# Layer-norm normalisation moved to GpSimd with deeper statistics buffering, an early ScalarE activation, and reordered per-step work on ScalarE, VectorE and TensorE

A Trainium2 kernel in raw Bass, reviewed for correctness before it was run.

## The reference

~~~python
import numpy as np
import jax
import jax.numpy as jnp
def _softmax(x, axis=-1):
    return jax.nn.softmax(x, axis=axis)
def _gelu(x):
    return jax.nn.gelu(x, approximate=True)
def _silu(x):
    return jax.nn.silu(x)
def _sigmoid(x):
    return jax.nn.sigmoid(x)
def _layernorm(x, axis=-1, eps=1e-05):
    m = jnp.mean(x, axis=axis, keepdims=True)
    v = jnp.var(x, axis=axis, keepdims=True)
    return (x - m) / jnp.sqrt(v + eps)
def _scatter_add(tgt, idx, src, axis=0):
    return tgt.at[idx].add(src)
def _segment_sum(src, seg, n):
    return jax.ops.segment_sum(src, seg, n)
kernel_name = 'mk_adj_preln_d1_adj_r2_3937d6'
def setup_inputs(seed: int=0):
    np.random.seed(seed)
    _w = jnp.asarray
    def _rec_inputs():
        import jax
        import jax.numpy as jnp
        _gk = jax.random.key(seed)
        x = 7.22e-05 + 1 * jax.random.normal(jax.random.fold_in(_gk, 1), (8, 2048, 128), jnp.float32)
        _a = jax.random.bernoulli(jax.random.fold_in(_gk, 2), 0.000976562, (2048, 2048))
        _a = jnp.logical_or(_a, jnp.swapaxes(_a, -1, -2))
        _a = jnp.logical_or(_a, jnp.eye(2048, dtype=bool))
        _af = _a.astype(jnp.float32)
        _af = _af * jax.random.uniform(jax.random.fold_in(_gk, 3), (2048, 2048), jnp.float32, 0.05, 0.119748)
        adj = _af
        return (x, adj)
    x, adj = _rec_inputs()
    def _L0_gnn_setup():
        import jax, jax.numpy as jnp
        import numpy as np
        B, N, F_IN, F_OUT = (8, 2048, 128, 128)
        key = jax.random.key(seed)
        k1, k2, k3 = jax.random.split(key, 3)
        H = jax.random.normal(k1, (B, N, F_IN), dtype=jnp.float32)
        W = jax.random.normal(k2, (F_IN, F_OUT), dtype=jnp.float32) * (1.0 / np.sqrt(F_IN))
        A = jax.random.normal(k3, (N, N), dtype=jnp.float32) * (1.414 * np.sqrt(2.0 / (N + N)))
        return {'H': H, 'W': W, 'A': A}
    _L0_gnn_all = _L0_gnn_setup()
    _L0_gnn_in = {k: v for k, v in _L0_gnn_all.items() if k in ('W',)}
    del _L0_gnn_all
    return {'x': x, 'adj': adj, 'L0_gnn_W': _L0_gnn_in['W']}
def reference(x, adj, L0_gnn_W):
    import jax
    import jax.numpy as jnp
    def _L0_gnn_ref(H, W, A):
        import jax, jax.numpy as jnp
        import numpy as np
        B, N, F_IN, F_OUT = (8, 2048, 128, 128)
        HW = jnp.einsum('bnf,fo->bno', H, W)
        A_norm = jax.nn.relu((A + A.T) * 0.5)
        D = jnp.sum(A_norm, axis=1)
        D_safe = jnp.where(D > 0, D, 1.0)
        d_inv_sqrt = jnp.where(D > 0, D_safe ** (-0.5), 0.0)
        DAD = d_inv_sqrt[:, None] * A_norm * d_inv_sqrt[None, :]
        L_norm = jnp.eye(N, dtype=H.dtype) - DAD
        out = jnp.einsum('nm,bmo->bno', L_norm, HW)
        return jax.nn.relu(out)
    h = jnp.maximum(_layernorm(x, axis=-1), 0.0)
    x = x + _L0_gnn_ref(h, L0_gnn_W, adj)
    return x
_drawn_inputs = setup_inputs
def setup_inputs(seed=0):
    import zlib
    import numpy as np
    out = dict(_drawn_inputs(seed))
    spreads = {}
    factors = {}
    for name, (base, spread) in spreads.items():
        noise = np.random.default_rng([zlib.crc32(name.encode()), seed]).standard_normal(out[name].shape)
        drawn = base * np.exp(spread * noise) if base else spread * noise
        out[name] = jnp.asarray(drawn.astype(out[name].dtype))
    for name, factor in factors.items():
        out[name] = (out[name] * factor).astype(out[name].dtype)
    return out
~~~

## The kernel before

This version passed the check below.

~~~python
from contextlib import ExitStack
import concourse.bass as bass
from concourse import mybir
from concourse.alu_op_type import AluOpType as ALU
F32 = mybir.dt.float32
F16 = mybir.dt.float16
U32 = mybir.dt.uint32
ACT = mybir.ActivationFunctionType
AX_X = mybir.AxisListType.X
P = 128
GRP = 4
WIDE = GRP * P
EPS = 1e-5
L_SCALE = 2.0 ** 14
H_SCALE = 2.0 ** 10
X_EARLY = 8
X_RING = 3
LN_OPS = 6
TMP_SLOTS = 2
LEAD = 3
def gnn_layer(nc, x, adj, w, out):
    B, N, F = x.shape
    T = N // P
    G = T // GRP
    HALVES = B // GRP
    STEPS = G * T
    assert (HALVES, F, w.shape[1]) == (2, P, P)
    jobs = []
    for n in range(T):
        for g in range(n // GRP):
            jobs.append(("pair", n, g))
        if n % GRP == GRP - 1:
            jobs += [("diag", n // GRP, 0), ("diag", n // GRP, 1)]
    jobs_of_row = [[j for j, job in enumerate(jobs)
                    if (job[1] if job[0] == "pair" else job[1] * GRP + GRP - 1) == n] for n in range(T)]
    relu_units = []
    for n in range(T):
        grp = n // GRP
        for j in jobs_of_row[n]:
            kind, a, b = jobs[j]
            if kind == "pair":
                relu_units.append((n, n, b, 2 * j + 1))
                if n % GRP == GRP - 1:
                    relu_units += [(n, GRP * b + i, grp, 2 * j + 2) for i in range(GRP)]
            else:
                relu_units += [(n, GRP * a + 2 * b + i, a, 2 * j + 1 + i) for i in range(2)]
    x_slot = [i // 2 for i in range(X_EARLY)]
    x_slot += [T + i for i in range(T - X_EARLY)]
    x_slot += [2 * T + (STEPS - T) * i // T for i in range(T)]
    drow_slot = [T] + [T + T * g - LEAD - 2 for g in range(1, G)]
    x_at = {}
    for u, slot in enumerate(x_slot):
        x_at.setdefault(slot, []).append(u)
    turned = []
    for slot in range(T + STEPS):
        turned += [("x", u) for u in x_at.get(slot, [])] + [("drow", g) for g in range(G) if drow_slot[g] == slot]
    turn_no = {job: i for i, job in enumerate(turned)}
    x_v = x.rearrange("(h b) (t p) f -> h t p b f", b=GRP, p=P)
    out_v = out.rearrange("(h b) (t p) f -> h t p b f", b=GRP, p=P)
    adj_v = adj.rearrange("(t p) m -> t p m", p=P)
    with ExitStack() as ctx:
        def sb(name, shape, dt=F32):
            return ctx.enter_context(nc.sbuf_tensor(name, shape, dt))
        def sem(name):
            return ctx.enter_context(nc.semaphore(name))
        S = sb("S", [P, T, N])
        L16 = S[:].bitcast(F16)
        hw_hi = sb("hw_hi", [P, HALVES, T, WIDE], F16)
        hw_lo = sb("hw_lo", [P, HALVES, T, WIDE], F16)
        x_ring = sb("x_ring", [P, X_RING, WIDE])
        hT = sb("hT", [P, 2, WIDE])
        tmp = sb("tmp", [P, TMP_SLOTS, WIDE])
        drow = sb("drow", [P, WIDE])
        sums = sb("sums", [P, GRP, WIDE])
        res = sb("res", [P, 2, WIDE])
        ident = sb("ident", [P, P])
        w_sb = sb("w_sb", [P, P])
        svec = sb("svec", [P, P])
        stats = sb("stats", [P, 2, GRP, 6])
        mv = sb("mv", [P, 2, GRP, 2])
        lnt = sb("lnt", [P, 2, 4, GRP])
        mhalf = sb("mhalf", [P, GRP])
        deg_part = sb("deg_part", [P, T, G])
        deg = sb("deg", [P, 6, T])
        dcol = sb("dcol", [P, T])
        ndcol = sb("ndcol", [P, T])
        ones, w_abs, w_raw, w_inv = (res[:, 0, i * P:(i + 1) * P] for i in range(4))
        w_sum = res[:, 1, 0:P]
        ps = ctx.enter_context(nc.psum_tensor("ps", [P, 8, WIDE], F32))
        early = [half16[:, 1].rearrange("p t w -> p (t w)").bitcast(F32) for half16 in (hw_hi, hw_lo)]
        def x_buf(u, b0=0, b1=GRP):
            if u < T:
                k = u % (T // 2)
                return early[u // (T // 2)][:, k * WIDE + b0 * P:k * WIDE + b1 * P]
            return x_ring[:, (u - T) % X_RING, b0 * P:b1 * P]
        adj_in = [sem(f"adj_in{n}") for n in range(T)]
        w_in = sem("w_in")
        x_early_in = [sem(f"x_early_in{u}") for u in range(T)]
        x_ring_in = [sem(f"x_ring_in{s}") for s in range(X_RING)]
        sums_in = [sem(f"sums_in{s}") for s in range(GRP)]
        out_done = [sem(f"out_done{s}") for s in range(GRP)]
        ident_zero = sem("ident_zero")
        ident_ready = sem("ident_ready")
        w_chain = sem("w_chain")
        w_summed = sem("w_summed")
        a_turned = sem("a_turned")
        a_added = sem("a_added")
        unit_relu = sem("unit_relu")
        deg_chain = sem("deg_chain")
        deg_safe = sem("deg_safe")
        deg_root = sem("deg_root")
        d_ready = sem("d_ready")
        stats_raw = sem("stats_raw")
        stats_ready = sem("stats_ready")
        ln_chain = sem("ln_chain")
        scale_ready = sem("scale_ready")
        xn_ready = sem("xn_ready")
        t_turned = sem("t_turned")
        t_taken = sem("t_taken")
        hw_done = sem("hw_done")
        hw_hi_ready = sem("hw_hi_ready")
        hw_lo_ready = sem("hw_lo_ready")
        l_diag = sem("l_diag")
        l_scaled = sem("l_scaled")
        l_hi_ready = sem("l_hi_ready")
        l_lo_ready = sem("l_lo_ready")
        prod_done = sem("prod_done")
        prod_taken = sem("prod_taken")
        sum_ready = sem("sum_ready")
        def load_x(queue, u):
            done = x_early_in[u] if u < T else x_ring_in[(u - T) % X_RING]
            queue.dma_start(x_buf(u).rearrange("p (b f) -> p b f", b=GRP), x_v[u // T, u % T]).then_inc(done, 16)
        block = ctx.enter_context(nc.Block())
        @block.sync
        def _(sp):
            load_x(sp, 0)
            sp.dma_start(w_raw, w).then_inc(w_in, 16)
            for u in range(1, X_EARLY):
                load_x(sp, u)
            for n in range(T):
                sp.dma_start(S[:, n, :], adj_v[n]).then_inc(adj_in[n], 16)
            for u in range(X_EARLY, T + X_RING):
                load_x(sp, u)
            for half in range(HALVES):
                for g in range(G):
                    first = GRP * (half * G + g)
                    for nb in range(GRP):
                        if first:
                            sp.wait_ge(out_done[nb], 4 * first)
                        sp.dma_start(sums[:, nb, :].rearrange("p (b f) -> p b f", b=GRP),
                                     x_v[half, GRP * g + nb]).then_inc(sums_in[nb], 16)
                    for nb in range(GRP):
                        sp.wait_ge(sum_ready, first + nb + 1)
                        sp.dma_start(out_v[half, GRP * g + nb],
                                     sums[:, nb, :].rearrange("p (b f) -> p b f", b=GRP)).then_inc(out_done[nb], 16)
            for nb in range(GRP):
                sp.wait_ge(out_done[nb], 16 * HALVES * G)
        @block.gpsimd
        def _(pool):
            nc.gpsimd.memset(ident[:], 0.0).then_inc(ident_zero, 1)
            nc.gpsimd.memset(mhalf[:], -0.5).then_inc(ident_zero, 1)
            pool.wait_ge(ident_zero, 2)
            nc.gpsimd.affine_select(out=ident[:], in_=ident[:], compare_op=ALU.not_equal, fill=1.0, base=0,
                                    pattern=[[-1, P]], channel_multiplier=1).then_inc(ident_ready, 1)
            for u in range(HALVES * T):
                neg_mean, v, y, t = (lnt[:, u % 2, i, :] for i in range(4))
                at = LN_OPS * u
                pool.wait_ge(stats_ready, u + 1)
                if u >= 2:
                    pool.wait_ge(xn_ready, u - 1)
                nc.gpsimd.tensor_scalar(v, mv[:, u % 2, :, 1], 1.0, EPS, ALU.mult, ALU.add).then_inc(ln_chain, 1)
                nc.gpsimd.tensor_scalar(neg_mean, mv[:, u % 2, :, 0], -1.0, 0.0, ALU.mult,
                                        ALU.add).then_inc(ln_chain, 1)
                pool.wait_ge(ln_chain, at + 1)
                nc.gpsimd.tensor_tensor(y, v, mhalf[:], ALU.pow).then_inc(ln_chain, 1)
                pool.wait_ge(ln_chain, at + 3)
                nc.gpsimd.tensor_tensor(t, v, y, ALU.mult).then_inc(ln_chain, 1)
                pool.wait_ge(ln_chain, at + 4)
                nc.gpsimd.tensor_tensor(t, t, y, ALU.mult).then_inc(ln_chain, 1)
                pool.wait_ge(ln_chain, at + 5)
                nc.gpsimd.tensor_scalar(t, t, -0.5, 1.5, ALU.mult, ALU.add).then_inc(ln_chain, 1)
                pool.wait_ge(ln_chain, at + 6)
                nc.gpsimd.tensor_tensor(y, y, t, ALU.mult).then_inc(scale_ready, 1)
        @block.scalar
        def _(act):
            def take_hT(u):
                act.wait_ge(t_turned, turn_no[("x", u)] + 1)
                if u >= 2:
                    act.wait_ge(hw_done, u - 1)
                nc.scalar.activation(hT[:, u % 2, :], ps[:, 4 + turn_no[("x", u)] % 2, :],
                                     ACT.Relu).then_inc(t_taken, 1)
                if T <= u < HALVES * T - X_RING:
                    load_x(act, u + X_RING)
            def take_drow(g):
                act.wait_ge(t_turned, turn_no[("drow", g)] + 1)
                if g:
                    act.wait_ge(l_scaled, T * g)
                nc.scalar.activation(drow[:], ps[:, 4 + turn_no[("drow", g)] % 2, :], ACT.Copy).then_inc(t_taken, 1)
            def split_hw_hi(u):
                act.wait_ge(hw_done, u + 1)
                nc.scalar.activation(hw_hi[:, u // T, u % T, :], ps[:, 6 + u % 2, :],
                                     ACT.Copy).then_inc(hw_hi_ready, 1)
            def split_l_hi(t):
                g, mt = t // T, t % T
                act.wait_ge(l_scaled, t + 1)
                nc.scalar.activation(L16[:, mt, 2 * g * WIDE:(2 * g + 1) * WIDE], tmp[:, t % TMP_SLOTS, :],
                                     ACT.Copy).then_inc(l_hi_ready, 1)
            def x_work(slot):
                for u in x_at.get(slot - 1, []):
                    split_hw_hi(u)
                for u in x_at.get(slot, []):
                    take_hT(u)
            for slot in range(T):
                for row, mt, g, adds in relu_units:
                    if row == slot:
                        act.wait_ge(a_added, adds)
                        piece = S[:, mt, g * WIDE:(g + 1) * WIDE]
                        nc.scalar.activation(piece, piece, ACT.Relu,
                                             accum_out=deg_part[:, mt, g:g + 1]).then_inc(unit_relu, 1)
                x_work(slot)
            act.wait_ge(deg_safe, 1)
            nc.scalar.activation(deg[:, 3, :], deg[:, 2, :], ACT.Sqrt).then_inc(deg_root, 1)
            for tau in range(STEPS):
                x_work(T + tau)
                for g in range(G):
                    if drow_slot[g] == T + tau:
                        take_drow(g)
                if tau == 0:
                    for t in range(LEAD):
                        split_l_hi(t)
                if tau + LEAD < STEPS:
                    split_l_hi(tau + LEAD)
            for u in x_at.get(T + STEPS - 1, []):
                split_hw_hi(u)
        @block.vector
        def _(dve):
            def statistics(u):
                if u < T:
                    dve.wait_ge(x_early_in[u], 16)
                else:
                    dve.wait_ge(x_ring_in[(u - T) % X_RING], 16 * ((u - T) // X_RING + 1))
                if u >= 2:
                    dve.wait_ge(scale_ready, u - 1)
                for b in range(GRP):
                    nc.vector.bn_stats(stats[:, u % 2, b, :], x_buf(u, b, b + 1)).then_inc(stats_raw, 1)
                for b in range(GRP):
                    dve.wait_ge(stats_raw, GRP * u + b + 1)
                    last = nc.vector.bn_aggr(mv[:, u % 2, b, :], stats[:, u % 2, b, :])
                last.then_inc(stats_ready, 1)
            def normalise(u):
                dve.wait_ge(scale_ready, u + 1)
                for b in range(GRP):
                    xs = x_buf(u, b, b + 1)
                    last = nc.vector.tensor_scalar(xs, xs, lnt[:, u % 2, 0, b:b + 1], lnt[:, u % 2, 2, b:b + 1],
                                                   ALU.add, ALU.mult)
                last.then_inc(xn_ready, 1)
            def split_hw_lo(u):
                dve.wait_ge(hw_hi_ready, u + 1)
                nc.vector.tensor_tensor(hw_lo[:, u // T, u % T, :], ps[:, 6 + u % 2, :],
                                        hw_hi[:, u // T, u % T, :], ALU.subtract).then_inc(hw_lo_ready, 1)
            def x_work(slot):
                for u in x_at.get(slot - 1, []):
                    split_hw_lo(u)
                for u in x_at.get(slot + 1, []):
                    normalise(u)
                for u in x_at.get(slot + 2, []):
                    statistics(u)
            def add_transposed(j):
                kind, a, b = jobs[j]
                bank = 2 * (j % 2)
                dve.wait_ge(a_turned, j + 1 if kind == "pair" else j + 2 - b)
                if kind == "pair":
                    row = S[:, a, b * WIDE:(b + 1) * WIDE]
                    col = S[:, GRP * b:GRP * (b + 1), a * P:(a + 1) * P]
                    nc.vector.tensor_tensor(row, ps[:, bank, :], row, ALU.add).then_inc(a_added, 1)
                    nc.vector.tensor_tensor(col, ps[:, bank + 1, :].rearrange("p (k c) -> p k c", k=GRP), col,
                                            ALU.add).then_inc(a_added, 1)
                else:
                    for i in range(2):
                        row = S[:, GRP * a + 2 * b + i, a * WIDE:(a + 1) * WIDE]
                        nc.vector.tensor_tensor(row, ps[:, bank + i, :], row, ALU.add).then_inc(a_added, 1)
            def scale_l(t):
                g, mt = t // T, t % T
                buf = tmp[:, t % TMP_SLOTS, :]
                if mt == 0:
                    dve.wait_ge(t_taken, turn_no[("drow", g)] + 1)
                if t >= TMP_SLOTS:
                    dve.wait_ge(l_lo_ready, t - TMP_SLOTS + 1)
                ins = nc.vector.scalar_tensor_tensor(buf, S[:, mt, g * WIDE:(g + 1) * WIDE], ndcol[:, mt:mt + 1],
                                                     drow[:], ALU.mult, ALU.mult)
                if mt // GRP == g:
                    ins.then_inc(l_diag, 1)
                    dve.wait_ge(l_diag, mt + 1)
                    d = buf[:, (mt % GRP) * P:(mt % GRP + 1) * P]
                    ins = nc.vector.scalar_tensor_tensor(d, ident[:], L_SCALE, d, ALU.mult, ALU.add)
                ins.then_inc(l_scaled, 1)
            def split_l_lo(t):
                g, mt = t // T, t % T
                dve.wait_ge(l_hi_ready, t + 1)
                nc.vector.tensor_tensor(L16[:, mt, (2 * g + 1) * WIDE:(2 * g + 2) * WIDE], tmp[:, t % TMP_SLOTS, :],
                                        L16[:, mt, 2 * g * WIDE:(2 * g + 1) * WIDE],
                                        ALU.subtract).then_inc(l_lo_ready, 1)
            def take_product(e):
                dve.wait_ge(prod_done, e + 1)
                if e >= 2:
                    dve.wait_ge(sum_ready, e - 1)
                nc.vector.scalar_tensor_tensor(
                    res[:, e % 2, :].rearrange("p (b f) -> p b f", b=GRP),
                    ps[:, e % GRP, :].rearrange("p (b f) -> p b f", b=GRP), 0.0,
                    svec[:].unsqueeze(1).to_broadcast([P, GRP, P]), ALU.max, ALU.mult).then_inc(prod_taken, 1)
            def add_x(e):
                dve.wait_ge(prod_taken, e + 1)
                dve.wait_ge(sums_in[e % GRP], 16 * (e // GRP + 1))
                nc.vector.tensor_tensor(sums[:, e % GRP, :], res[:, e % 2, :], sums[:, e % GRP, :],
                                        ALU.add).then_inc(sum_ready, 1)
            def finish_group(first):
                take_product(first)
                for nb in range(1, GRP):
                    take_product(first + nb)
                    add_x(first + nb - 1)
                add_x(first + GRP - 1)
            nc.vector.memset(ones, 1.0).then_inc(w_chain, 1)
            dve.wait_ge(w_in, 16)
            nc.vector.scalar_tensor_tensor(w_abs, w_raw, -1.0, w_raw, ALU.mult, ALU.max).then_inc(w_chain, 1)
            for slot in (0, 1):
                for u in x_at[slot]:
                    statistics(u)
                    if slot == 0:
                        normalise(u)
            dve.wait_ge(w_summed, 1)
            nc.vector.tensor_scalar(w_sum, ps[:, 6, 0:P], 1e-30, None, ALU.max).then_inc(w_chain, 1)
            dve.wait_ge(w_chain, 3)
            nc.vector.tensor_scalar(w_sum.bitcast(U32), w_sum.bitcast(U32), 0x7F800000, None,
                                    ALU.bitwise_and).then_inc(w_chain, 1)
            dve.wait_ge(w_chain, 4)
            nc.vector.reciprocal(w_inv, w_sum).then_inc(w_chain, 1)
            nc.vector.tensor_scalar(svec[:], w_sum, 1.0 / (L_SCALE * H_SCALE), None, ALU.mult)
            dve.wait_ge(w_chain, 5)
            nc.vector.scalar_tensor_tensor(w_sb[:], w_raw, H_SCALE, w_inv, ALU.mult, ALU.mult).then_inc(w_chain, 1)
            for slot in range(T):
                for j in jobs_of_row[slot]:
                    add_transposed(j)
                x_work(slot)
            D, none, safe, root, y, t = (deg[:, i, :] for i in range(6))
            dve.wait_ge(unit_relu, len(relu_units))
            nc.vector.reduce_sum(D, deg_part[:], AX_X).then_inc(deg_chain, 1)
            dve.wait_ge(deg_chain, 1)
            nc.vector.tensor_scalar(none, D, 0.0, None, ALU.is_le).then_inc(deg_chain, 1)
            dve.wait_ge(deg_chain, 2)
            nc.vector.tensor_tensor(safe, D, none, ALU.add).then_inc(deg_safe, 1)
            dve.wait_ge(deg_root, 1)
            nc.vector.reciprocal(y, root).then_inc(deg_chain, 1)
            dve.wait_ge(deg_chain, 3)
            nc.vector.tensor_tensor(t, safe, y, ALU.mult).then_inc(deg_chain, 1)
            dve.wait_ge(deg_chain, 4)
            nc.vector.tensor_tensor(t, t, y, ALU.mult).then_inc(deg_chain, 1)
            dve.wait_ge(deg_chain, 5)
            nc.vector.tensor_scalar(t, t, -0.5, 1.5, ALU.mult, ALU.add).then_inc(deg_chain, 1)
            nc.vector.tensor_scalar(none, D, 0.0, None, ALU.is_gt).then_inc(deg_chain, 1)
            dve.wait_ge(deg_chain, 6)
            nc.vector.tensor_tensor(y, y, t, ALU.mult).then_inc(deg_chain, 1)
            dve.wait_ge(deg_chain, 8)
            nc.vector.tensor_tensor(dcol[:], y, none, ALU.mult).then_inc(d_ready, 1)
            nc.vector.scalar_tensor_tensor(ndcol[:], y, -L_SCALE, none, ALU.mult, ALU.mult).then_inc(deg_chain, 1)
            dve.wait_ge(deg_chain, 9)
            for tau in range(STEPS):
                if tau == 0:
                    x_work(T)
                    scale_l(0)
                    for t in range(LEAD):
                        scale_l(t + 1)
                        split_l_lo(t)
                elif tau % T == 0:
                    finish_group(GRP * (tau // T - 1))
                if tau + LEAD + 1 < STEPS:
                    scale_l(tau + LEAD + 1)
                if tau + LEAD < STEPS:
                    split_l_lo(tau + LEAD)
                if tau:
                    x_work(T + tau)
            for u in x_at.get(T + STEPS - 1, []):
                split_hw_lo(u)
            for first in range(GRP * (G - 1), GRP * G * HALVES, GRP):
                finish_group(first)
        @block.tensor
        def _(pe):
            pe.wait_ge(w_chain, 2)
            nc.tensor.matmul(ps[:, 6, 0:P], ones, w_abs, start=True, stop=True).then_inc(w_summed, 1)
            pe.wait_ge(ident_ready, 1)
            def turn_adj(j):
                kind, a, b = jobs[j]
                bank = 2 * (j % 2)
                if j >= 2:
                    pe.wait_ge(a_added, 2 * (j - 1))
                for i in range(GRP if kind == "pair" else 2):
                    if kind == "pair":
                        nc.tensor.transpose(ps[:, bank, i * P:(i + 1) * P],
                                            S[:, GRP * b + i, a * P:(a + 1) * P], ident[:])
                        last = nc.tensor.transpose(ps[:, bank + 1, i * P:(i + 1) * P],
                                                   S[:, a, (GRP * b + i) * P:(GRP * b + i + 1) * P], ident[:])
                    else:
                        r = GRP * a + 2 * b + i
                        for k in range(GRP):
                            last = nc.tensor.transpose(ps[:, bank + i, k * P:(k + 1) * P],
                                                       S[:, GRP * a + k, r * P:(r + 1) * P], ident[:])
                last.then_inc(a_turned, 1)
            def turn(job):
                i = turn_no[job]
                if i >= 2:
                    pe.wait_ge(t_taken, i - 1)
                for k in range(GRP):
                    if job[0] == "x":
                        src = x_buf(job[1], k, k + 1)
                    else:
                        src = dcol[:, GRP * job[1] + k:GRP * job[1] + k + 1].to_broadcast([P, P])
                    last = nc.tensor.transpose(ps[:, 4 + i % 2, k * P:(k + 1) * P], src, ident[:])
                last.then_inc(t_turned, 1)
            def multiply_w(u):
                pe.wait_ge(t_taken, turn_no[("x", u)] + 1)
                if u == 0:
                    pe.wait_ge(w_chain, 6)
                if u >= 2:
                    pe.wait_ge(hw_lo_ready, u - 1)
                for b in range(GRP):
                    last = nc.tensor.matmul(ps[:, 6 + u % 2, b * P:(b + 1) * P], hT[:, u % 2, b * P:(b + 1) * P],
                                            w_sb[:], start=True, stop=True)
                last.then_inc(hw_done, 1)
            def x_work(slot):
                for u in x_at.get(slot - 1, []):
                    multiply_w(u)
                for u in x_at.get(slot, []):
                    pe.wait_ge(xn_ready, u + 1)
                    turn(("x", u))
            rows_in = 0
            for slot in range(T):
                if jobs_of_row[slot]:
                    for n in range(rows_in, slot + 1):
                        pe.wait_ge(adj_in[n], 16)
                    rows_in = slot + 1
                for j in jobs_of_row[slot]:
                    turn_adj(j)
                x_work(slot)
            def products(g, half, mt, taken):
                for nb in range(GRP):
                    if mt == 0 and taken is not None:
                        pe.wait_ge(prod_taken, taken + nb + 1)
                    acc = ps[:, nb, :]
                    hi, lo = (L16[:, mt, bass.ds(g * (2 * WIDE) + part * WIDE + nb * P, P)] for part in (0, 1))
                    nc.tensor.matmul(acc, hi, hw_hi[:, half, mt, :], start=(mt == 0), stop=False)
                    nc.tensor.matmul(acc, hi, hw_lo[:, half, mt, :], start=False, stop=False)
                    last = nc.tensor.matmul(acc, lo, hw_hi[:, half, mt, :], start=False, stop=(mt == T - 1))
                    if mt == T - 1:
                        last.then_inc(prod_done, 1)
            for tau in range(STEPS):
                g, mt = tau // T, tau % T
                x_work(T + tau)
                for gg in range(G):
                    if drow_slot[gg] == T + tau:
                        if gg == 0:
                            pe.wait_ge(d_ready, 1)
                        turn(("drow", gg))
                pe.wait_ge(l_lo_ready, tau + 1)
                if g == 0:
                    pe.wait_ge(hw_lo_ready, mt + 1)
                products(g, 0, mt, GRP * (g - 1) if g else None)
            for u in x_at.get(T + STEPS - 1, []):
                multiply_w(u)
            pe.wait_ge(hw_lo_ready, HALVES * T)
            with pe.Fori(0, G) as g:
                for mt in range(T):
                    products(g, 1, mt, g * GRP + GRP * (G - 1))
_INS = ["x", "adj", "L0_gnn_W"]
def kernel(**inputs):
    import numpy as _np
    import concourse.bacc as _bacc
    from concourse import mybir as _mybir
    from concourse.bass_utils import run_bass_kernel_spmd as _run
    nc = _bacc.Bacc("TRN2", target_bir_lowering=False, num_devices=1, dynamic_dma_scratch_size=1024)
    arrays, args = {}, []
    for name in _INS:
        a = _np.ascontiguousarray(inputs[name])
        arrays[f"in_{name}_dram"] = a
        args.append(nc.dram_tensor(f"in_{name}_dram", a.shape, _mybir.dt.from_np(a.dtype), kind="ExternalInput").ap())
    x = arrays["in_x_dram"]
    out = nc.dram_tensor("out_0_dram", x.shape, _mybir.dt.from_np(x.dtype), kind="ExternalOutput").ap()
    gnn_layer(nc, *args, out)
    r = _run(nc, [arrays], core_ids=[0])
    return r.results[0]["out_0_dram"]
~~~

## The change

The change takes the layer-norm normalisation off VectorE. GpSimd already computes the negated mean and inverse root, so it now also applies them in place to the x tile and signals `xn_ready` itself. `mv` grows to eight slots so that VectorE can run statistics three slots ahead. ScalarE issues a small `Square` at the start to bring in its activation table early, and each step serves the `drow` turn and the L splits before the x work so that the product pipeline is fed first.

~~~diff
--- before.py
+++ after.py
@@ -14,9 +14,11 @@
 L_SCALE = 2.0 ** 14
 H_SCALE = 2.0 ** 10
 X_EARLY = 8
 X_RING = 3
-LN_OPS = 6
+LN_SLOTS = 8
+STATS_LEAD = 3
+LN_OPS = 7
 TMP_SLOTS = 2
 LEAD = 3
 def gnn_layer(nc, x, adj, w, out):
     B, N, F = x.shape
@@ -52,9 +54,9 @@
     for u, slot in enumerate(x_slot):
         x_at.setdefault(slot, []).append(u)
     turned = []
     for slot in range(T + STEPS):
-        turned += [("x", u) for u in x_at.get(slot, [])] + [("drow", g) for g in range(G) if drow_slot[g] == slot]
+        turned += [("drow", g) for g in range(G) if drow_slot[g] == slot] + [("x", u) for u in x_at.get(slot, [])]
     turn_no = {job: i for i, job in enumerate(turned)}
     x_v = x.rearrange("(h b) (t p) f -> h t p b f", b=GRP, p=P)
     out_v = out.rearrange("(h b) (t p) f -> h t p b f", b=GRP, p=P)
     adj_v = adj.rearrange("(t p) m -> t p m", p=P)
@@ -76,9 +78,9 @@
         ident = sb("ident", [P, P])
         w_sb = sb("w_sb", [P, P])
         svec = sb("svec", [P, P])
         stats = sb("stats", [P, 2, GRP, 6])
-        mv = sb("mv", [P, 2, GRP, 2])
+        mv = sb("mv", [P, LN_SLOTS, GRP, 2])
         lnt = sb("lnt", [P, 2, 4, GRP])
         mhalf = sb("mhalf", [P, GRP])
         deg_part = sb("deg_part", [P, T, G])
         deg = sb("deg", [P, 6, T])
@@ -112,9 +114,8 @@
         d_ready = sem("d_ready")
         stats_raw = sem("stats_raw")
         stats_ready = sem("stats_ready")
         ln_chain = sem("ln_chain")
-        scale_ready = sem("scale_ready")
         xn_ready = sem("xn_ready")
         t_turned = sem("t_turned")
         t_taken = sem("t_taken")
         hw_done = sem("hw_done")
@@ -165,12 +166,10 @@
             for u in range(HALVES * T):
                 neg_mean, v, y, t = (lnt[:, u % 2, i, :] for i in range(4))
                 at = LN_OPS * u
                 pool.wait_ge(stats_ready, u + 1)
-                if u >= 2:
-                    pool.wait_ge(xn_ready, u - 1)
-                nc.gpsimd.tensor_scalar(v, mv[:, u % 2, :, 1], 1.0, EPS, ALU.mult, ALU.add).then_inc(ln_chain, 1)
-                nc.gpsimd.tensor_scalar(neg_mean, mv[:, u % 2, :, 0], -1.0, 0.0, ALU.mult,
+                nc.gpsimd.tensor_scalar(v, mv[:, u % LN_SLOTS, :, 1], 1.0, EPS, ALU.mult, ALU.add).then_inc(ln_chain, 1)
+                nc.gpsimd.tensor_scalar(neg_mean, mv[:, u % LN_SLOTS, :, 0], -1.0, 0.0, ALU.mult,
                                         ALU.add).then_inc(ln_chain, 1)
                 pool.wait_ge(ln_chain, at + 1)
                 nc.gpsimd.tensor_tensor(y, v, mhalf[:], ALU.pow).then_inc(ln_chain, 1)
                 pool.wait_ge(ln_chain, at + 3)
@@ -179,9 +178,14 @@
                 nc.gpsimd.tensor_tensor(t, t, y, ALU.mult).then_inc(ln_chain, 1)
                 pool.wait_ge(ln_chain, at + 5)
                 nc.gpsimd.tensor_scalar(t, t, -0.5, 1.5, ALU.mult, ALU.add).then_inc(ln_chain, 1)
                 pool.wait_ge(ln_chain, at + 6)
-                nc.gpsimd.tensor_tensor(y, y, t, ALU.mult).then_inc(scale_ready, 1)
+                nc.gpsimd.tensor_tensor(y, y, t, ALU.mult).then_inc(ln_chain, 1)
+                pool.wait_ge(ln_chain, at + 7)
+                for b in range(GRP):
+                    xs = x_buf(u, b, b + 1)
+                    last = nc.gpsimd.tensor_scalar(xs, xs, neg_mean[:, b:b + 1], y[:, b:b + 1], ALU.add, ALU.mult)
+                last.then_inc(xn_ready, 1)
         @block.scalar
         def _(act):
             def take_hT(u):
                 act.wait_ge(t_turned, turn_no[("x", u)] + 1)
@@ -209,8 +213,9 @@
                 for u in x_at.get(slot - 1, []):
                     split_hw_hi(u)
                 for u in x_at.get(slot, []):
                     take_hT(u)
+            nc.scalar.activation(deg[:, 5, 0:1], mhalf[:, 0:1], ACT.Square)
             for slot in range(T):
                 for row, mt, g, adds in relu_units:
                     if row == slot:
                         act.wait_ge(a_added, adds)
@@ -220,17 +225,18 @@
                 x_work(slot)
             act.wait_ge(deg_safe, 1)
             nc.scalar.activation(deg[:, 3, :], deg[:, 2, :], ACT.Sqrt).then_inc(deg_root, 1)
             for tau in range(STEPS):
-                x_work(T + tau)
-                for g in range(G):
-                    if drow_slot[g] == T + tau:
-                        take_drow(g)
                 if tau == 0:
+                    take_drow(0)
                     for t in range(LEAD):
                         split_l_hi(t)
                 if tau + LEAD < STEPS:
                     split_l_hi(tau + LEAD)
+                for g in range(1, G):
+                    if drow_slot[g] == T + tau:
+                        take_drow(g)
+                x_work(T + tau)
             for u in x_at.get(T + STEPS - 1, []):
                 split_hw_hi(u)
         @block.vector
         def _(dve):
@@ -238,33 +244,24 @@
                 if u < T:
                     dve.wait_ge(x_early_in[u], 16)
                 else:
                     dve.wait_ge(x_ring_in[(u - T) % X_RING], 16 * ((u - T) // X_RING + 1))
-                if u >= 2:
-                    dve.wait_ge(scale_ready, u - 1)
+                if u >= LN_SLOTS:
+                    dve.wait_ge(xn_ready, u - LN_SLOTS + 1)
                 for b in range(GRP):
                     nc.vector.bn_stats(stats[:, u % 2, b, :], x_buf(u, b, b + 1)).then_inc(stats_raw, 1)
                 for b in range(GRP):
                     dve.wait_ge(stats_raw, GRP * u + b + 1)
-                    last = nc.vector.bn_aggr(mv[:, u % 2, b, :], stats[:, u % 2, b, :])
+                    last = nc.vector.bn_aggr(mv[:, u % LN_SLOTS, b, :], stats[:, u % 2, b, :])
                 last.then_inc(stats_ready, 1)
-            def normalise(u):
-                dve.wait_ge(scale_ready, u + 1)
-                for b in range(GRP):
-                    xs = x_buf(u, b, b + 1)
-                    last = nc.vector.tensor_scalar(xs, xs, lnt[:, u % 2, 0, b:b + 1], lnt[:, u % 2, 2, b:b + 1],
-                                                   ALU.add, ALU.mult)
-                last.then_inc(xn_ready, 1)
             def split_hw_lo(u):
                 dve.wait_ge(hw_hi_ready, u + 1)
                 nc.vector.tensor_tensor(hw_lo[:, u // T, u % T, :], ps[:, 6 + u % 2, :],
                                         hw_hi[:, u // T, u % T, :], ALU.subtract).then_inc(hw_lo_ready, 1)
             def x_work(slot):
                 for u in x_at.get(slot - 1, []):
                     split_hw_lo(u)
-                for u in x_at.get(slot + 1, []):
-                    normalise(u)
-                for u in x_at.get(slot + 2, []):
+                for u in x_at.get(slot + STATS_LEAD, []):
                     statistics(u)
             def add_transposed(j):
                 kind, a, b = jobs[j]
                 bank = 2 * (j % 2)
@@ -321,13 +318,11 @@
                 add_x(first + GRP - 1)
             nc.vector.memset(ones, 1.0).then_inc(w_chain, 1)
             dve.wait_ge(w_in, 16)
             nc.vector.scalar_tensor_tensor(w_abs, w_raw, -1.0, w_raw, ALU.mult, ALU.max).then_inc(w_chain, 1)
-            for slot in (0, 1):
-                for u in x_at[slot]:
+            for slot in range(STATS_LEAD):
+                for u in x_at.get(slot, []):
                     statistics(u)
-                    if slot == 0:
-                        normalise(u)
             dve.wait_ge(w_summed, 1)
             nc.vector.tensor_scalar(w_sum, ps[:, 6, 0:P], 1e-30, None, ALU.max).then_inc(w_chain, 1)
             dve.wait_ge(w_chain, 3)
             nc.vector.tensor_scalar(w_sum.bitcast(U32), w_sum.bitcast(U32), 0x7F800000, None,
@@ -364,9 +359,8 @@
             nc.vector.scalar_tensor_tensor(ndcol[:], y, -L_SCALE, none, ALU.mult, ALU.mult).then_inc(deg_chain, 1)
             dve.wait_ge(deg_chain, 9)
             for tau in range(STEPS):
                 if tau == 0:
-                    x_work(T)
                     scale_l(0)
                     for t in range(LEAD):
                         scale_l(t + 1)
                         split_l_lo(t)
@@ -375,10 +369,9 @@
                 if tau + LEAD + 1 < STEPS:
                     scale_l(tau + LEAD + 1)
                 if tau + LEAD < STEPS:
                     split_l_lo(tau + LEAD)
-                if tau:
-                    x_work(T + tau)
+                x_work(T + tau)
             for u in x_at.get(T + STEPS - 1, []):
                 split_hw_lo(u)
             for first in range(GRP * (G - 1), GRP * G * HALVES, GRP):
                 finish_group(first)
@@ -452,14 +445,14 @@
                     if mt == T - 1:
                         last.then_inc(prod_done, 1)
             for tau in range(STEPS):
                 g, mt = tau // T, tau % T
-                x_work(T + tau)
                 for gg in range(G):
                     if drow_slot[gg] == T + tau:
                         if gg == 0:
                             pe.wait_ge(d_ready, 1)
                         turn(("drow", gg))
+                x_work(T + tau)
                 pe.wait_ge(l_lo_ready, tau + 1)
                 if g == 0:
                     pe.wait_ge(hw_lo_ready, mt + 1)
                 products(g, 0, mt, GRP * (g - 1) if g else None)
~~~

## The check

The check is the build for the chip, then a run in the instruction-level simulator with its race detector on. The run must end, and the outputs must be finite and agree with the reference within bounds. The ways it can end:

A. it passes
B. a data race: two accesses to the same memory (SBUF, PSUM or DRAM) that nothing orders, a PSUM bank conflict among them
C. a semaphore race: a wait that different increments can meet, or an increment or clear that is not ordered with a wait and can change what the wait sees
D. deadlock or hang: instructions wait on each other for ever, whether the build finds the cycle, the simulator stops, or the run times out
E. NaN or inf turns up in an output or on the way
F. wrong values: finite, but they differ from the reference by more than the check allows
G. a read of memory that was never written or still holds another tile's data, or an access out of bounds
H. the build refuses the kernel: no space, an operand or instruction that the hardware rules do not allow, or a check of the builder such as low-precision accumulation
I. the chip stops the program with an error

## The review, before the run

**ScalarE prologue (least trusted).** The new first ScalarE instruction is `nc.scalar.activation(deg[:, 5, 0:1], mhalf[:, 0:1], ACT.Square)`. `mhalf` is written by GpSimd in the same block: `nc.gpsimd.memset(mhalf[:], -0.5).then_inc(ident_zero, 1)`.
- Only GpSimd waits on `ident_zero`. ScalarE has no wait before the `Square`; its first wait is `a_added` or `t_turned`, later in program order.
- Before the change `mhalf` was read only by GpSimd, behind `pool.wait_ge(ident_zero, 2)`. Now a second engine reads it and nothing orders that read after the memset.
- The Trainium skill's "Trainium Architecture — The Big Picture" says engines run their own streams and meet only through semaphores.
- The Trainium skill's "ScalarE: Activation LUTs" gives about 1.28 µs for a table load. The read therefore probably lands after the two short memsets and sees -0.5, but timing is not an order for a race detector.
- If the read came first it would be a read of memory that was never written. The result is unused, since VectorE later overwrites all of `t`.
- The write to `deg[:, 5, 0:1]` is safe: VectorE writes `t` only after `deg_root`, which a later ScalarE instruction raises.

**x tiles.** DMA, then `bn_stats`, then `stats_ready`, then the in-place GpSimd `tensor_scalar`, then `xn_ready`, then the TensorE transpose. Each link has a wait. The ring reload in `take_hT(u)` follows `t_turned`, so it follows both the GpSimd write and the TensorE read. The early x buffers alias half 1 of `hw_hi` and `hw_lo`. Those are first overwritten at u=16, behind `hw_done` 17.

**`mv`.** Slot u%8 is rewritten behind `xn_ready >= u-7`, so tile u-8 has been normalised. **`lnt`.** It is now used by GpSimd alone, with two slots, and the `ln_chain` waits of the tile between order each slot's reuse. The normalise waits `at + 7`, after both `neg_mean` and the final `y`.

**`ln_chain`.** There are seven increments per tile and LN_OPS is 7, so it ends at 224. The waits at +1, +3, +4, +5, +6 and +7 match the increments. No use of `scale_ready` remains.

**Statistics coverage.** The prologue does u=0..5 and slot 0 does 6 and 7. Slots 13, 14 and 15 do 8, 9 and 10. Slots 16–20 do 11–15, and slots 29, 32, …, 74 do 16–31. Every tile occurs once, in order. Tile 19 is taken at slot 38 and needs the load issued at slot 32.

**Turn order.** x0–x7 are 0–7, drow0 is 8, x8–x15 are 9–16, drow1 is 17 and x16 is 18. The two shared slots are 16 and 59. In both, `turned`, TensorE and ScalarE all put drow first, so `t_turned`, `t_taken` and the parity of banks 4 and 5 agree.

**Deadlock.**
- At step 11 ScalarE runs `split_l_hi(14)`, then `take_drow(1)`, which waits `l_scaled >= 16`. VectorE runs `scale_l(15)` at that step, needing only `l_lo_ready >= 14` from step 10.
- At step 43 the numbers are 46, 48 and 47, and they close the same way.
- At step 1 `split_hw_lo(8)` needs ScalarE's hi split, which needs `multiply_w(8)`, which needs `take_hT(8)` from step 0. There is no cycle.

**`drow`, `tmp`, `hT`, banks 0–3 and 6–7.** Their guards `l_scaled`, `l_lo_ready`, `hw_done`, `prod_taken` and `hw_lo_ready` are unchanged and still cover the new order.

**Space.** The tensors sum to 228,176 bytes per partition. The Trainium skill's "SBUF — State Buffer" gives 224 KiB, or 229,376; less the 1,024-byte scratch that is 228,352. Only 176 bytes remain before padding and builder constants, so a refusal is possible, though the change adds just 192 bytes.

**Numerics.** The formula and operand order of the normalisation are the same; only the engine differs.

Chances: A 0.06, B 0.76, C 0.01, D 0.02, E 0.04, F 0.01, G 0.04, H 0.05, I 0.01.

Forecast: B

## The result

The version failed with a data race.

~~~text
RaceCondition: Single-core race (core 0)
READ(mhalf) without proper synchronization with prior op WRITE(mhalf) which is Pool instruction #6, but this READ is only synchronized with Pool instructions through #4.
Prior Instruction I-219 :  PL Memset out=[dt.float32@mhalf_set:[[4, 128], [1, 4]]] mode=Const constant=3204448256  update:S[ident_zero]++1
Current Instruction I-802 : ACT Activation out=[dt.float32@deg_set+80:[[96, 128], [1, 1]]] in=[dt.float32@mhalf_set:[[4, 128], [1, 1]], 0, 1, 0] func=ActivationFunctionType.Square 
~~~

## The repair

A later version passed the same check. Against the failing version:

~~~diff
--- before.py
+++ after.py
@@ -214,7 +214,8 @@
                     split_hw_hi(u)
                 for u in x_at.get(slot, []):
                     take_hT(u)
-            nc.scalar.activation(deg[:, 5, 0:1], mhalf[:, 0:1], ACT.Square)
+            act.wait_ge(ident_ready, 1)
+            nc.scalar.activation(deg[:, 5, 0:1], ident[:, 0:1], ACT.Sqrt)
             for slot in range(T):
                 for row, mt, g, adds in relu_units:
                     if row == slot:
~~~

## Why

**The fault.** The change gives ScalarE a new first instruction, `nc.scalar.activation(deg[:, 5, 0:1], mhalf[:, 0:1], ACT.Square)`. Its input is filled by GpSimd with `nc.gpsimd.memset(mhalf[:], -0.5).then_inc(ident_zero, 1)`. ScalarE has no wait before the `Square`, and only GpSimd ever waits on `ident_zero`, in `pool.wait_ge(ident_zero, 2)`. So nothing places the read after the memset.

In the earlier version `mhalf` was read only by GpSimd, in the `ALU.pow` instruction, which follows that wait. The added line made ScalarE a second reader and gave it no semaphore.

**How the message comes about.**
- The prior instruction is a Pool `Memset` on `mhalf_set` with constant 3204448256. That is 0xBF000000, the fp32 pattern of -0.5, and its update is `S[ident_zero]++1`, so it is the `mhalf` memset.
- The current instruction is an ACT `Square` writing `deg_set+80`. `deg` is `[P, 6, T]` with T = 16, so row 5 starts at element 5 × 16 = 80. This is the new line.
- The memset is Pool instruction #6, and the read is ordered only with Pool instructions through #4. The order ScalarE has therefore ends before this memset. The message does not say what gives the order through #4.

**What the repair does.** The cure is `act.wait_ge(ident_ready, 1)`. `ident_ready` is raised by the `affine_select`, which GpSimd issues after `pool.wait_ge(ident_zero, 2)`, so both memsets and the select are complete when ScalarE passes. GpSimd waits only on its own memsets up to that point, so the added wait closes no cycle. It is a real ordering and does not merely silence the check.

The other repaired line changes the operand to `ident[:, 0:1]` and the function to `ACT.Sqrt`. Neither removes the race. `ident` is also written by GpSimd, by a memset and by the select, so reading it without the wait would be unordered in the same way (not run). The two edits belong together: the square root of -0.5 is not a real number, while `ident` holds only 0 and 1. `Sqrt` is also the function ScalarE uses later for `deg[:, 3, :]`, so a start on that function touches its table rather than the race.

A smaller repair would keep `mhalf` and `Square` and add only `act.wait_ge(ident_zero, 2)` or `act.wait_ge(ident_ready, 1)` in front (not run).

**What else the runs show.** The repair differs from the failing version in these lines alone, and it passed. The GpSimd normalise, the eight `mv` slots, the seven `ln_chain` increments and the reordered steps are therefore sound under this check. The build also fits.

**Not settled.** No run has the wait alone or the new operand alone. The message reports a missing order, not a wrong value. No timing shows what either activation gains.

## On a chip

By the code, the missing order would exist on a chip too, and the read could find whatever `mhalf` held before. The outputs should not suffer, because the one value per partition in `deg[:, 5, 0:1]` is never used: VectorE overwrites all of `t` after `dve.wait_ge(deg_root, 1)`, and ScalarE raises `deg_root` later in its program. This rests on the code alone; no chip run is shown.

## The review in hindsight

The review was right in both cause and letter, and it named the exact pair of instructions the tool reported.

The deciding step was to list the readers of `mhalf` before and after the change. It noted that "Before the change `mhalf` was read only by GpSimd", that "ScalarE has no wait before the `Square`", and that `ident_zero` has no waiter other than GpSimd.

It also refused to let a likely timing stand in for an order. It estimated that a table load would probably delay the read past the memsets, and still wrote that "timing is not an order for a race detector". An instruction whose result is discarded could easily have been waved through at that point.

Its other findings, on the `mv` slots, the `ln_chain` counts, the turn order and the steps where ScalarE takes `drow`, agree with the passing run, which left those lines unchanged. The narrow space margin it worked out was a fair doubt, and that run settled it.

## What to carry to other kernels

When a change adds an instruction on another engine, even a warm-up whose result is thrown away, list each operand's writer and find the wait on the reading engine that follows that write. A constant filled once at the start and used safely by one engine is not thereby ordered for a second engine. A likely delay, such as a table load, does not replace a semaphore; when adding the wait, check that its count cannot be met before the write itself is complete.
